# Transformer block stack: gated FFNs, windowed differential attention, delta-rule layer

A Trainium2 kernel in raw Bass, and a series of changes to it. Each change is traced through the code, then its result is given.

The kernel keeps the activations in `X` and runs feed-forward layers, a windowed differential attention over 16 heads and a delta-rule layer, each engine with its own program and explicit semaphores. In attention every head has `NT` = 8 token tiles, and the running tile number is `n = NT * h + t`. The tensor engine makes scores, transposes and products in PSUM banks; the vector engine masks, subtracts and normalises; the scalar engine does the exponentials, the relu and the copies out of PSUM; GpSimd finishes the rotary sums. The stages of one tile are spread over several slots, so each engine works on different tiles in one slot. Most buffers have two halves picked by `t % 2`, and counts such as `sc_done`, `ex_done`, `pt_done` and `ot_copied` guard their reuse.

## The inputs

The reference program's inputs, by name, type and shape:

~~~text
L0_attn_x: float32 [1, 1024, 256]
L0_attn_Wq: float32 [256, 2048]
L0_attn_Wk: float32 [256, 512]
L0_attn_Wv: float32 [256, 512]
L0_attn_Wo: float32 [2048, 256]
L0_attn_lam: float32 [16]
L0_ffn_gate_w: float32 [704, 256]
L0_ffn_up_w: float32 [704, 256]
L0_ffn_down_w: float32 [256, 704]
L0_ffn_gate_s: float32 [704]
L0_ffn_up_s: float32 [704]
L0_ffn_down_s: float32 [256]
L1_attn_Wq: float32 [256, 2048]
L1_attn_Wk: float32 [256, 2048]
L1_attn_Wv: float32 [256, 2048]
L1_attn_conv_q: float32 [2048, 4]
L1_attn_conv_k: float32 [2048, 4]
L1_attn_conv_v: float32 [2048, 4]
L1_attn_A_log: float32 [1, 1, 16, 1]
L1_attn_Wfa: float32 [256, 128]
L1_attn_Wfb: float32 [128, 2048]
L1_attn_dt_bias: float32 [2048]
L1_attn_Wb: float32 [256, 16]
L1_attn_Wga: float32 [256, 128]
L1_attn_Wgb: float32 [128, 2048]
L1_attn_norm_w: float32 [128]
L1_attn_Wo: float32 [2048, 256]
L1_ffn_lut: float32 [16]
L1_ffn_gate_idx: int32 [688, 256]
L1_ffn_up_idx: int32 [688, 256]
L1_ffn_down_idx: int32 [256, 688]
~~~

## The kernel

This version passes the check below. Parts that the changes do not touch are left out, as marked.

~~~python
from contextlib import ExitStack
import concourse.bass as bass
from concourse import mybir
F32 = mybir.dt.float32
I32 = mybir.dt.int32
ALU = mybir.AluOpType
ACT = mybir.ActivationFunctionType
P = 128
S = 1024
D = 256
NT = S // P
KC = D // P
HALF = S // 2
H = 16
G = 4
WIN = 64
WK = P + WIN
F0 = 704
F1 = 688
MT = 6
LUTN = 16
LN_EPS = 1e-5
SCALE0 = 1.0 / 8.0
LEVELS = 7
C_GS, C_US, C_LUT, C_LAM, C_NW, C_END = 0, 6, 12, 28, 44, 45
UP1 = 2 * KC * F1
LW = (UP1 + MT * D) // 2
W_Q, W_K, W_V, W_F, W_G, W_C, W_DT, W_AL, W_END = 0, 256, 512, 768, 896, 1024, 1036, 1037, 1038
def wait(eng, sem, value):
    if isinstance(value, int) and value <= 0:
        return
    eng.wait_ge(sem, value)
class Arena:
    def __init__(self, whole, start=0):
        self.whole, self.at = whole, start
    def take(self, *shape, dt=F32):
        n = 1
        for s in shape:
            n *= s
        cols = n if dt in (F32, I32) else -(-n // 4)
        ap = self.whole[:, self.at:self.at + cols]
        self.at += cols
        assert self.at <= self.whole.shape[1], self.at
        if dt != F32:
            ap = ap.bitcast(dt)
        if len(shape) > 1:
            names = "abcd"[:len(shape)]
            ap = ap.rearrange(f"p ({' '.join(names)}) -> p {' '.join(names)}",
                              **{n: s for n, s in zip(names, shape)})
        return ap
def inner(fw, m):
    return min(P, fw - m * P)
def macaron(nc, x_in, small, ident_in, f0_up, f0_down, f0_ds, rope_in, mask_in,
            a_wq, a_wkv, a_wo, f1_idx, d_w, d_fa, d_wb, a_dwo, sel_in, out, w1_dram, beta_dram, count=6):
    with ExitStack() as ctx:
        def sb(name, shape, dt=F32):
            return ctx.enter_context(nc.sbuf_tensor(name, shape, dt))
        def sem(name):
            return ctx.enter_context(nc.semaphore(name))
        bank = [ctx.enter_context(nc.psum_tensor(f"bank{i}", [P, HALF], F32)) for i in range(8)]
        X = sb("x", [P, NT, D])
        XT = sb("xt", [P, KC, S])
        SM = sb("small_vectors", [P, C_END])
        ident = sb("ident", [P, P])
        stats = sb("ln_stats", [P, NT, 6])
        mv = sb("ln_mean_var", [P, NT, 2])
        rstd = sb("ln_rstd", [P, NT])
        veps = sb("ln_var_eps", [P, NT])
        mhalf = sb("minus_half", [P, NT])
        arena = sb("arena", [P, 48300])
        A = Arena(arena)
        XN = A.take(NT, D)
        WU = A.take(2, KC, F0)
        WD = A.take(MT, D)
        WU1 = arena[:, NT * D:NT * D + 2 * KC * F1]
        WU1R = WU1.rearrange("p (w k f) -> p w k f", w=2, k=KC)
        DS = A.take(D)
        GT = A.take(2, HALF)
        HT = A.take(2, MT, HALF)
        YT = A.take(2, 2, D)
        IDX = A.take(LW, dt=I32)
# ... lines 82 to 84 left out
        OT = arena[:, top:].rearrange("p (h s) -> p h s", h=H)
        WKV = arena[:, top + (H - 2) * S:].rearrange("p (k n) -> p k n", k=KC)
        WO = arena[:, 0:H * D].rearrange("p (h n) -> p h n", h=H)
        A = Arena(arena, H * D)
        YTR = arena[:, A.at:A.at + 2 * KC * HALF].rearrange("p (b n s) -> p b n s", b=2, n=KC)
        KZ = A.take(G, 2, WIN + S)
        COS = A.take(S)
        SIN = A.take(S)
        MASK = A.take(2, WK)
        VV = A.take(NT, G * P)
        VLO = A.take(NT, G * P)
        QT = A.take(2, S)
        RA = A.take(S)
        RB = A.take(S)
        WQ = A.take(2, KC, P)
        SMK = A.take(2, 2, WK)
        EX = A.take(2, 2, WK)
        DF = A.take(2, WK)
        DR = A.take(2, WK)
        PT = A.take(2, 2, P)
        ON = A.take(2, P)
        NMX = A.take(2, 2)
        ES = A.take(4, 2)
        CF = A.take(2, 2)
        DSUM = A.take(2, 1)
        DN = A.take(2, 2)
        assert A.at <= top, A.at
        A = Arena(arena)
        KD_WO = A.take(2, 2, D)
        DW = A.take(2, W_END)
        EPS6 = A.take(1)
        SQJ = A.take(P)
        FA = A.take(KC, 2 * P)
        WB = A.take(KC, H)
        FT = A.take(2, S)
        BROW = A.take(S)
        BTOK = A.take(NT, H)
        BB = A.take(2, S)
        RAW = A.take(3, 4 + S)
        CT = A.take(3, S)
        ZZ = A.take(S)
        ZC = A.take(S)
        GG = A.take(S)
        TT = A.take(S)
        KQ = A.take(2, 2, S)
        KL = A.take(2, S)
        TC = A.take(2, NT)
        MB = A.take(2, NT, 2, P)
        YY = A.take(2, NT, P)
        XX = A.take(NT, P)
        PM = A.take(NT, P)
        VB = A.take(2, NT, P)
        KT = A.take(2, NT, P)
        SG = A.take(2, S)
        SS = A.take(P)
        RR = A.take(2, P)
        DL = A.take(2, P)
        OO = A.take(NT, P)
        ONM = A.take(NT, P)
        OP = A.take(2, S)
        YACC = A.take(KC, S)
        SSQ = A.take(2, NT)
        MSQ = A.take(2, NT)
        RM = A.take(3, NT)
        AL = A.take(2, 2)
        ONES = A.take(P)
        MK = A.take(2 * LEVELS * P // 2 + P, dt=I32)
        MKU = MK[:, 0:LEVELS * 64].rearrange("p (l n) -> p l n", l=LEVELS)
        MKL = MK[:, LEVELS * 64:2 * LEVELS * 64].rearrange("p (l n) -> p l n", l=LEVELS)
        MKD = MK[:, 2 * LEVELS * 64:]
# ... lines 155 to 169 left out
        rp_done, rope_read, rope_sum = sem("rope_proj"), sem("rope_read"), sem("rope_sum")
        sc_done, sc_masked, ex_done, cf1, cf2 = sem("scores"), sem("masked"), sem("exp"), sem("cf1"), sem("cf2")
        df_done, relu_done, den1, den2 = sem("diff"), sem("relu"), sem("den1"), sem("den2")
        pt_done, pt_copied, pv_done, on_done = sem("pt"), sem("pt_copied"), sem("pv"), sem("on")
        ot_done, ot_copied = sem("ot"), sem("ot_copied")
# ... lines 175 to 195 left out
        block = ctx.enter_context(nc.Block())
        def delta_rule_slots(eng, slot):
            slot(None, 0, 1, 0)
            for h in range(3):
                slot(h, h + 1, h % 2, h // 2)
            with eng.Fori(0, H // 4 - 1) as i:
                for r in range(3, 7):
                    slot(4 * i + r, 4 * i + r + 1, r % 2, r // 2 % 2)
            slot(H - 1, None, 1, 1)
        @block.sync
        def _(sp):
            for hf in range(2):
                sp.dma_start(X[:, 4 * hf:4 * hf + 4, :], x_v[:, 4 * hf:4 * hf + 4, :]).then_inc(x_in_sem[hf], 16)
            sp.dma_start(SM[:], small).then_inc(const_loaded, 16)
            sp.dma_start(ident[:], ident_in).then_inc(const_loaded, 16)
            def load_ffn(f):
                up, down = (f0_up, f0_down) if f < 2 else (w1_dram[:, 0:UP1], w1_dram[:, UP1:])
                sp.dma_start(WU1 if f >= 2 else WU, up).then_inc(w_loaded, 16)
                sp.dma_start(WD, down).then_inc(w_loaded, 16)
# ... lines 215 to 219 left out
                def head(n, par):
                    sp.dma_start(DW[:, par], d_w[n]).then_inc(dr_w[par], 16)
                    sp.dma_start(BB[:, par], beta_dram.rearrange("h (a s) -> h a s", a=1)[n].broadcast_to([P, S])).then_inc(dr_bb[par], 16)
                def pair(m, par):
                    sp.dma_start(KD_WO[:, par], a_dwo[m]).then_inc(dr_wo[par], 16)
# ... lines 225 to 230 left out
                def next_head(n, par):
                    sp.wait_ge(kq0_ready, n - 1)
                    head(n, par)
# ... lines 234 to 282 left out
        def _(pe):
# ... lines 284 to 291 left out
            def ffn_up(f, u, hf, tiles):
                fw = F0 if f < 2 else F1
                wait(pe, xt_ready, 2 * (2 * u + hf + 1))
                for m in tiles:
                    n = (2 * f + hf) * MT + m
                    rows = inner(fw, m)
                    wait(pe, silu_done, n - 1)
                    wait(pe, h_done, n - 1)
                    for w, done in ((0, gate_done), (1, up_done)):
                        for k in range(KC):
                            last = pe.matmul(bank[2 * w + n % 2][0:rows, :],
                                             (WU if f < 2 else WU1R)[:, w, k, m * P:m * P + rows],
                                             XT[:, k, hf * HALF:(hf + 1) * HALF], start=(k == 0), stop=(k == KC - 1))
                        last.then_inc(done, 1)
            def ffn_down(f, hf):
# ... lines 307 to 309 left out
                for pair in range(2):
# ... lines 311 to 314 left out
                    for j in range(2):
                        t = 2 * pair + j
                        for m in range(MT):
                            rows = inner(fw, m)
                            last = pe.matmul(bank[4 + pair][:, j * D:(j + 1) * D], HT[0:rows, hf, m, t * P:(t + 1) * P],
                                             WD[0:rows, m, :], start=(m == 0), stop=(m == MT - 1))
                    last.then_inc(down_done, 1)
            def ffn(f, u):
# ... lines 323 to 331 left out
            def attention():
# ... lines 333 to 349 left out
                def project(h, par, load):
                    pe.wait_ge(at_wq[par], load)
                    for hf in range(2):
                        pe.wait_ge(rope_read, 2 * (G + h) - 1 + hf)
                        for k in range(KC):
                            last = pe.matmul(bank[6 + hf][:], WQ[:, par, k, :], XT[:, k, hf * HALF:(hf + 1) * HALF],
                                             start=(k == 0), stop=(k == KC - 1))
                        last.then_inc(rp_done, 1)
                def scores(h, par, t, g):
                    n = NT * h + t
                    if t == 0:
                        pe.wait_ge(rope_sum, 2 * G + h + 1)
                    wait(pe, sc_masked, n - 1)
                    pe.matmul(bank[t % 2][:, 0:2 * WK].rearrange("p (a k) -> p a k", a=2), QT[:, par, t * P:(t + 1) * P],
                              KZ[:, g, :, t * P:t * P + WK], start=True, stop=True).then_inc(sc_done, 1)
                def turn(h, t):
                    n = NT * h + t
                    pe.wait_ge(const_loaded, 32)
                    pe.wait_ge(relu_done, n + 1)
                    wait(pe, pt_copied, n - 1)
                    b = bank[2 + t % 2]
                    pe.transpose(b[:, P:2 * P], DR[:, t % 2, WIN:WK], ident[:])
                    pe.transpose(b[0:WIN, 0:P], DR[:, t % 2, 0:WIN], ident[:]).then_inc(pt_done, 1)
                def weigh(h, t, g):
                    n = NT * h + t
                    pe.wait_ge(pt_copied, n + 1)
                    wait(pe, on_done, n)
                    pe_v = VV[:, t, :].rearrange("p (g d) -> p g d", g=G)[:, g, :]
                    last = pe.matmul(bank[4][:, 0:P], PT[:, t % 2, 1, :], pe_v, start=True, stop=(t == 0))
                    if t > 0:
                        lo = VLO[0:WIN, t - 1, :].rearrange("p (g d) -> p g d", g=G)[:, g, :]
                        last = pe.matmul(bank[4][:, 0:P], PT[0:WIN, t % 2, 0, :], lo, start=False, stop=True)
                    last.then_inc(pv_done, 1)
                def turn_out(h, t):
                    n = NT * h + t
                    pe.wait_ge(on_done, n + 1)
                    wait(pe, ot_copied, n)
                    pe.transpose(bank[5][:, 0:P], ON[:, t % 2, :], ident[:]).then_inc(ot_done, 1)
                def slot(h, par, t, first):
                    scores(h, par, t, h // G)
                    for lag, stage in ((2, turn), (3, weigh), (4, turn_out)):
                        if t >= lag:
                            a, b = h, t - lag
                        elif not first:
                            a, b = h - 1, t - lag + NT
                        else:
                            continue
                        if stage is weigh:
                            stage(a, b, a // G)
                        else:
                            stage(a, b)
                project(0, 0, 16)
                pe.wait_ge(v_lo, 16)
                for par in range(2):
                    for t in range(NT):
                        slot(par, par, t, par == 0)
                        if t == 3:
                            project(par + 1, 1 - par, 16 * (1 + par))
                with pe.Fori(1, H // 2 - 1) as i:
                    for par in range(2):
                        for t in range(NT):
                            slot(2 * i + par, par, t, False)
                            if t == 3:
                                project(2 * i + par + 1, 1 - par, i * 16 + 16 + 16 * par)
                for par in range(2):
                    for t in range(NT):
                        slot(H - 2 + par, par, t, False)
                        if t == 3 and par == 0:
                            project(H - 1, 1, 16 * (H // 2))
                for t in range(NT, NT + 4):
                    if t - 2 < NT:
                        turn(H - 1, t - 2)
                    if t - 3 < NT:
                        weigh(H - 1, t - 3, G - 1)
                    turn_out(H - 1, t - 4)
            def project_out(a, u, ots):
                pe.wait_ge(wo_loaded, 16 * (a + 1))
                for hf in range(2):
                    for m in range(KC):
                        wait(pe, wo_copied, 4 * a + 2 * hf + m - 1)
                        if hf == 0 and m == 0:
                            pe.wait_ge(ots[0], ots[1])
                        for h in range(H):
                            last = pe.matmul(bank[m][:], WO[:, h, m * P:(m + 1) * P], OT[:, h, hf * HALF:(hf + 1) * HALF],
                                             start=(h == 0), stop=(h == H - 1))
                        last.then_inc(wo_done, 1)
                for hf in range(2):
                    pe.wait_ge(wo_copied, 4 * a + 2 * hf + 2)
                    for pair in range(2):
                        if hf:
                            pe.wait_ge(x_ready, 4 * u + pair + 1)
                        for j in range(2):
                            for m in range(KC):
                                last = pe.transpose(bank[2 + pair][:, j * D + m * P:j * D + (m + 1) * P],
                                                    YTR[:, hf, m, (2 * pair + j) * P:(2 * pair + j + 1) * P], ident[:])
                        last.then_inc(wo_turned, 1)
            def use(b, before):
                wait(pe, free[b], before)
# ... lines 448 to 468 left out
            def dr_piece(n, par, j):
# ... lines 470 to 478 left out
                else:
                    w = (j - 6) // 2
                    last = pe.matmul(bank[b][:], DW[:, par, W_F + w * P:W_F + (w + 1) * P], FT[:, w, rhs], start=True, stop=True)
                last.then_inc(full[b], 1)
            def dr_norms(n, par):
                for hf in range(2):
                    use(hf, n * (16 - hf) + 5)
                    pe.wait_ge(sq_ready, 2 * n + 2)
                    pe.matmul(bank[hf][:], ONES, RAW[:, 1, 4 + hf * HALF:4 + (hf + 1) * HALF], start=True,
                              stop=True).then_inc(full[hf], 1)
                use(0, 16 * n + 6)
                for t in range(NT):
                    last = pe.matmul(bank[0][:, t:t + 1], RAW[:, 0, 4 + t * P:4 + (t + 1) * P], ONES[:, 0:1], start=True, stop=True)
                last.then_inc(full[0], 1)
                for gr in range(2):
# ... lines 494 to 499 left out
            def dr_level(n, par, lv, gr):
# ... lines 501 to 510 left out
                for t in range(4):
# ... lines 512 to 517 left out
                    if lv >= 0:
                        o = o.rearrange("p (w b s) -> p w b s", w=2, s=s)
                    last = pe.matmul(o, KL[:, par, c * P:(c + 1) * P], rhs, start=True, stop=True)
                last.then_inc(full[gr], 1)
            def dr_turn_level0(n, par, gr):
# ... lines 523 to 528 left out
            def dr_left(n, par, lv, gr):
# ... lines 530 to 534 left out
                for t in range(4):
                    c = 4 * gr + t
                    last = pe.matmul(bank[b][:, t * P:(t + 1) * P], MB[:, par, c, 0, :], XX[:, c, :], start=True, stop=True)
                last.then_inc(full[b], 1)
            def dr_right(n, par, lv, gr):
# ... lines 540 to 578 left out
            def dr_predict(h, par, c):
                use(3, 8 * h + 7 * (h + 1) + c)
                if c:
                    use(2, 7 * h + 7 * (h + 1) + c - 1)
                    pe.wait_ge(free[5], 7 * h + 6 * (h + 1) + c)
                    pe.matmul(bank[2][:, 0:P], KQ[:, par, 0, c * P:(c + 1) * P], SS, start=True, stop=True).then_inc(full[2], 1)
                    pe.matmul(bank[3][:, 0:P], KQ[:, par, 1, c * P:(c + 1) * P], SS, start=True, stop=False)
            def dr_solve(h, par, c):
# ... lines 587 to 589 left out
                r = RR[:, c % 2, :] if c else VB[:, par, 0, :]
                pe.matmul(bank[4][:, 0:P], YY[:, par, c, :], r, start=True, stop=True).then_inc(full[4], 1)
            def dr_update(h, par, c):
                pe.wait_ge(free[4], 8 * h + 6 * (h + 1) + c + 1)
                if c < NT - 1:
                    use(5, 7 * h + 6 * (h + 1) + c)
                    pe.matmul(bank[5][:, 0:P], KT[:, par, c, :], DL[:, c % 2, :], start=True, stop=True).then_inc(full[5], 1)
                pe.matmul(bank[3][:, 0:P], MB[:, par, c, 1, :], DL[:, c % 2, :], start=(c == 0), stop=True).then_inc(full[3], 1)
            def dr_turn_out(h):
                pe.wait_ge(on_ready, h + 1)
# ... lines 600 to 604 left out
            def dr_slot(h, n, par, q):
                for c in range(NT):
                    if h is not None:
                        dr_predict(h, par, c)
                    if n is not None:
                        dr_piece(n, 1 - par, c)
                    if h is not None:
                        dr_solve(h, par, c)
                    if n is not None and c >= 6:
                        dr_piece(n, 1 - par, c + 2)
                    if h is not None:
                        dr_update(h, par, c)
                if n is not None:
                    dr_norms(n, 1 - par)
                if h is not None:
                    dr_turn_out(h)
                    if par == 1:
                        pe.wait_ge(dr_wo[q], dr_wo_count(h, q))
                        dr_project_pair(h, q)
                if n is not None:
                    dr_levels(n, 1 - par)
            def dr_wo_count(h, q):
                return 4 * (h - 1 - 2 * q) + 16
# ... lines 628 to 667 left out
        def _(act):
# ... lines 669 to 673 left out
            def silu(f, hf, tiles):
                fw = F0 if f < 2 else F1
                for m in tiles:
                    n = (2 * f + hf) * MT + m
                    rows = inner(fw, m)
                    act.wait_ge(gate_done, n + 1)
                    wait(act, h_done, n - 1)
                    scale = SM[0:rows, C_GS + m:C_GS + m + 1] if f < 2 else 1.0
                    act.activation(GT[0:rows, n % 2, :], bank[n % 2][0:rows, :], ACT.Silu, scale=scale).then_inc(silu_done, 1)
            def ffn(f, u):
                silu(f, 0, range(MT))
# ... lines 685 to 688 left out
            def attention():
                ln_copy(1, 1)
                for t in range(NT):
                    act.wait_ge(v_done, t + 1)
                    act.copy(VV[:, t, :], bank[4 + t % 2][:]).then_inc(v_copied, 1)
                def exps(h, t):
                    n = NT * h + t
                    par = t % 2
                    act.wait_ge(sc_masked, n + 1)
                    wait(act, df_done, n - 1)
                    wait(act, den1, n - 3)
                    e = EX[:, t % 2, :, :]
                    for a in range(2):
                        last = act.activation(e[:, a, :], SMK[:, t % 2, a, :], ACT.Exp, bias=NMX[:, t % 2, a:a + 1],
                                              scale=-1.0, accum_out=ES[:, t % 4, a:a + 1])
                    last.then_inc(ex_done, 1)
                def relu(h, t):
                    n = NT * h + t
                    act.wait_ge(df_done, n + 1)
                    wait(act, pt_done, n - 1)
                    wait(act, den1, n - 1)
                    act.activation(DR[:, t % 2, :], DF[:, t % 2, :], ACT.Relu, scale=-1.0,
                                   accum_out=DSUM[:, t % 2, 0:1]).then_inc(relu_done, 1)
                def pt_copy(h, t):
                    n = NT * h + t
                    act.wait_ge(pt_done, n + 1)
                    wait(act, pv_done, n - 1)
                    b = bank[2 + t % 2]
                    act.copy(PT[0:WIN, t % 2, 0, :], b[0:WIN, 0:P])
                    act.copy(PT[:, t % 2, 1, :], b[:, P:2 * P]).then_inc(pt_copied, 1)
                def ot_copy(h, t):
                    n = NT * h + t
                    act.wait_ge(ot_done, n + 1)
                    act.copy(OT[:, h, t * P:(t + 1) * P], bank[5][:, 0:P]).then_inc(ot_copied, 1)
                def slot(h, t, first):
                    exps(h, t)
                    for lag, stage in ((1, relu), (2, pt_copy), (4, ot_copy)):
                        if t >= lag:
                            stage(h, t - lag)
                        elif not first:
                            stage(h - 1, t - lag + NT)
                for par in range(2):
                    for t in range(NT):
                        slot(par, t, par == 0)
                with act.Fori(1, H // 2) as i:
                    for par in range(2):
                        for t in range(NT):
                            slot(2 * i + par, t, False)
                relu(H - 1, NT - 1)
                for t in range(NT - 2, NT):
                    pt_copy(H - 1, t)
                for t in range(NT - 4, NT):
                    ot_copy(H - 1, t)
            def wo_copy(a):
                for n in range(4):
                    act.wait_ge(wo_done, 4 * a + n + 1)
                    act.copy(YTR[:, n // 2, n % 2, :], bank[n % 2][:]).then_inc(wo_copied, 1)
            def dr_prelude():
                ln_copy(4, 1)
                for j in range(4):
                    act.wait_ge(f_done, j + 1)
                    last = act.copy(FT[:, j // 2, (j % 2) * HALF:(j % 2 + 1) * HALF], bank[j][:])
# ... lines 751 to 764 left out
            def dr_gate_in(n, par, hf):
                act.wait_ge(full[hf], n * (16 - hf) + 4)
                act.activation(ZZ[:, hf * HALF:(hf + 1) * HALF], bank[hf][:], ACT.Identity,
                               bias=DW[:, par, W_DT:W_DT + 1]).then_inc(free[hf], 1)
            def dr_silu(n, x):
                act.wait_ge(conv_step, 9 * n + 3 * x + 3)
                act.activation(CT[:, x], CT[:, x], ACT.Silu).then_inc(silu_ready, 1)
            def dr_squares(n):
                act.wait_ge(silu_ready, 3 * n + 2)
                for x in range(2):
                    act.activation(RAW[:, x, 4:], CT[:, x], ACT.Square).then_inc(sq_ready, 1)
            def dr_out_gate(n, par, hf):
                act.wait_ge(full[hf], n * (16 - hf) + 5)
                act.activation(SG[:, par, hf * HALF:(hf + 1) * HALF], bank[hf][:], ACT.Sigmoid).then_inc(free[hf], 1)
# ... lines 779 to 801 left out
            def dr_keys(n, par):
                for gr in range(2):
                    act.wait_ge(full[6], 4 * n + gr + 1)
                    act.copy(KT[:, par, 4 * gr:4 * gr + 4, :], bank[6][:].rearrange("p (c k) -> p c k", c=4)).then_inc(free[6], 1)
            def dr_delta(h, c):
                act.wait_ge(full[4], 8 * h + 6 * (h + 1) + c + 1)
                act.copy(DL[:, c % 2, :], bank[4][:, 0:P]).then_inc(free[4], 1)
            def dr_output(h, par, c):
                act.wait_ge(full[3], 8 * h + 7 * (h + 1) + c + 1)
                act.copy(OO[:, c, :], bank[3][:, 0:P])
                act.activation(SQJ, bank[3][:, 0:P], ACT.Square, accum_out=MSQ[:, par, c:c + 1]).then_inc(free[3], 1)
            def dr_slot(h, n, par, q):
                for c in range(NT):
                    if h is not None:
                        dr_delta(h, c)
                    if n is not None:
                        if c < 6:
                            dr_raw(n, 1 - par, c)
                        else:
                            dr_gate_in(n, 1 - par, c - 6)
                    if h is not None:
                        dr_output(h, par, c)
                    if n is not None and c in (4, 6):
                        dr_silu(n, c // 2 - 2)
                if n is not None:
                    dr_silu(n, 2)
                    dr_squares(n)
# ... lines 829 to 835 left out
            def delta_rule():
                dr_prelude()
                act.wait_ge(dr_set, 1)
                delta_rule_slots(act, dr_slot)
# ... lines 840 to 856 left out
        def _(pool):
            def ln_rsqrt(u, hf):
                pool.wait_ge(ln_eps, 2 * u + hf + 1)
                ts = slice(4 * hf, 4 * hf + 4)
                pool.tensor_tensor(rstd[:, ts], veps[:, ts], mhalf[:, ts], ALU.pow).then_inc(ln_rstd, 1)
            def attention():
                def rope_k(g):
                    pool.wait_ge(rope_read, 2 * g + 2)
                    for a in range(2):
                        r = slice(64 * a, 64 * a + 64)
                        pool.tensor_tensor(KZ[r, g, a, WIN:], RA[r], RB[r], ALU.add).then_inc(rope_sum, 1)
                def rope_q(h, par):
                    pool.wait_ge(rope_read, 2 * (G + h) + 2)
                    wait(pool, sc_done, NT * (h - 1))
                    pool.tensor_tensor(QT[:, par], RA, RB, ALU.add).then_inc(rope_sum, 1)
                pool.wait_ge(at_zero, 1)
                for g in range(G):
                    rope_k(g)
                for h in range(2):
                    rope_q(h, h)
                with pool.Fori(1, H // 2) as i:
                    for par in range(2):
                        rope_q(2 * i + par, par)
            def dr_slot(h, n, par, q):
                if h is not None:
                    pool.wait_ge(rm2, h + 1)
                    pool.tensor_tensor(RM[:, 2], RM[:, 1], mhalf[:], ALU.pow).then_inc(rm_ready, 1)
                if n is not None:
                    pool.wait_ge(gate_ready, n + 1)
                    pool.wait_ge(silu_ready, 3 * n + 1)
                    pool.tensor_tensor(KQ[:, 1 - par, 1], CT[:, 0], GG, ALU.mult).then_inc(kq1_ready, 1)
            def delta_rule():
                delta_rule_slots(pool, dr_slot)
            pool.memset(mhalf[:], -0.5).then_inc(consts_set, 1)
            pool.wait_ge(consts_set, 1)
            ln_rsqrt(0, 0)
            ln_rsqrt(0, 1)
            if count > 1:
                ln_rsqrt(1, 0)
                ln_rsqrt(1, 1)
            if count > 1:
                attention()
            if count > 2:
                ln_rsqrt(2, 0)
                ln_rsqrt(2, 1)
            for u in range(3, count):
                if u == 5:
                    delta_rule()
                ln_rsqrt(u, 0)
                ln_rsqrt(u, 1)
            if count == 5:
                delta_rule()
        @block.vector
        def _(dve):
# ... lines 911 to 932 left out
            def ffn_hidden(f, hf, tiles):
                fw = F0 if f < 2 else F1
                wait(dve, down_done, 2 * (2 * (f - 1) + hf + 1) if f else 0)
                for m in tiles:
                    n = (2 * f + hf) * MT + m
                    rows = inner(fw, m)
                    dve.wait_ge(up_done, n + 1)
                    dve.wait_ge(silu_done, n + 1)
                    u, g = bank[2 + n % 2][0:rows, :], GT[0:rows, n % 2, :]
                    if f < 2:
                        last = dve.scalar_tensor_tensor(out=HT[0:rows, hf, m, :], in0=u,
                                                        scalar=SM[0:rows, C_US + m:C_US + m + 1], in1=g,
                                                        op0=ALU.mult, op1=ALU.mult)
                    else:
                        last = dve.tensor_tensor(HT[0:rows, hf, m, :], u, g, ALU.mult)
                    last.then_inc(h_done, 1)
            def ffn_add(f, u, hf):
# ... lines 950 to 1002 left out
            def attention():
# ... lines 1004 to 1009 left out
                def rope(j):
                    wait(dve, rope_sum, 2 * j if isinstance(j, int) and j < G else G + j)
                    for hf in range(2):
                        cs = slice(hf * HALF, (hf + 1) * HALF)
                        dve.wait_ge(rp_done, 2 * j + hf + 1)
                        b = bank[6 + hf]
                        dve.tensor_tensor(RA[:, cs], b[:], COS[:, cs], ALU.mult)
                        dve.tensor_tensor(RB[0:64, cs], b[64:P, :], SIN[64:P, cs], ALU.mult)
                        dve.tensor_tensor(RB[64:P, cs], b[0:64, :], SIN[0:64, cs], ALU.mult).then_inc(rope_read, 1)
                def mask(h, t):
                    n = NT * h + t
                    dve.wait_ge(at_const, 48)
                    dve.wait_ge(sc_done, n + 1)
                    wait(dve, ex_done, n - 1)
                    dve.nop(nofuse=True)
                    for a in range(2):
                        last = dve.tensor_tensor_reduce(SMK[:, t % 2, a, :], bank[t % 2][:, a * WK:(a + 1) * WK],
                                                        MASK[:, 0 if t == 0 else 1, :], -SCALE0, 3e38, ALU.add,
                                                        ALU.min, NMX[:, t % 2, a:a + 1])
                    last.then_inc(sc_masked, 1)
                def diff(h, t):
                    n = NT * h + t
                    dve.wait_ge(ex_done, n + 1)
                    s, c = ES[:, t % 4, :], CF[:, t % 2, :]
# ... lines 1034 to 1042 left out
                    dve.scalar_tensor_tensor(out=DF[:, t % 2, :], in0=e[:, 1, :], scalar=c[:, 1:2], in1=e[:, 0, :],
                                             op0=ALU.mult, op1=ALU.subtract).then_inc(df_done, 1)
                def denominator(h, t):
                    n = NT * h + t
                    dve.wait_ge(relu_done, n + 1)
# ... lines 1048 to 1051 left out
                    dve.wait_ge(den1, n + 1)
                    dve.reciprocal(d[:, 1:2], d[:, 0:1]).then_inc(den2, 1)
                def rows(h, t):
                    n = NT * h + t
                    dve.wait_ge(pv_done, n + 1)
                    dve.wait_ge(den2, n + 1)
                    wait(dve, ot_done, n - 1)
                    dve.tensor_scalar(ON[:, t % 2, :], bank[4][:, 0:P], DN[:, t % 2, 1:2], None,
                                      ALU.mult).then_inc(on_done, 1)
                def slot(h, t, first):
                    mask(h, t)
                    for lag, stage in ((1, diff), (2, denominator), (3, rows)):
                        if t >= lag:
                            stage(h, t - lag)
                        elif not first:
                            stage(h - 1, t - lag + NT)
                for j in range(G + 1):
                    rope(j)
                for par in range(2):
                    for t in range(NT):
                        slot(par, t, par == 0)
                        if t == 4:
                            rope(G + par + 1)
                with dve.Fori(1, H // 2 - 1) as i:
                    for par in range(2):
                        for t in range(NT):
                            slot(2 * i + par, t, False)
                            if t == 4:
                                rope(G + 2 * i + par + 1)
                for par in range(2):
                    for t in range(NT):
                        slot(H - 2 + par, t, False)
                        if t == 4 and par == 0:
                            rope(G + H - 1)
                for t in range(NT, NT + 3):
                    for lag, stage in ((1, diff), (2, denominator), (3, rows)):
                        if t - lag < NT:
                            stage(H - 1, t - lag)
            def add_out(a, u):
                for n in range(4):
                    dve.wait_ge(wo_turned, 4 * a + n + 1)
                    x = X[:, 2 * n:2 * n + 2, :]
                    dve.tensor_tensor(x, bank[2 + n % 2][:].rearrange("p (t d) -> p t d", t=2), x,
                                      ALU.add).then_inc(x_ready, 1)
            def dr_conv(n, par, x, j):
                if j == 0:
                    dve.wait_ge(free[0], 16 * n + x + 1)
# ... lines 1099 to 1104 left out
            def dr_rhs(h, par, c):
                dve.wait_ge(full[2], 7 * h + 7 * (h + 1) + c)
                dve.tensor_tensor(RR[:, c % 2, :], VB[:, par, c, :], bank[2][:, 0:P], ALU.subtract).then_inc(free[2], 1)
# ... lines 1108 to 1159 left out
            def dr_select(n, par, lv, gr):
# ... lines 1161 to 1165 left out
                if lv < 0:
                    out = MB[:, par, 4 * gr:4 * gr + 4, 1, :]
                    dve.nop(nofuse=True)
                    dve.copy_predicated(out, MKD.rearrange("p (a k) -> p a k", a=1).broadcast_to([P, 4, P]),
                                        bank[gr][:].rearrange("p (c k) -> p c k", c=4)).then_inc(free[gr], 1)
                    return
                dve.wait_ge(free[gr], n * (16 - gr) + 8 - gr + lv + 1)
                if lv == 1:
                    dve.wait_ge(y0_ready, 2 * n + gr + 1)
                s = 1 << lv
                out = MB[:, par, 4 * gr:4 * gr + 4].rearrange("p c w (b r s) -> p (c w) b r s", r=2, s=s)[:, :, :, 1, :]
                mask = MKU[:, lv, :].rearrange("p (a b s) -> p a b s", a=1, s=s).broadcast_to([P, 8, 64 // s, s])
                dve.nop(nofuse=True)
                dve.copy_predicated(out, mask, bank[gr][:].rearrange("p (c b s) -> p c b s", c=8, s=s)).then_inc(free[gr], 1)
            def dr_advance(n, par, lv, gr):
                s = 1 << lv
                cs = slice(gr * HALF, (gr + 1) * HALF)
                nb = HALF // s
                src = GG if lv == 0 else TT[:, S - 2 * (S >> lv):]
                t = src[:, gr * nb:gr * nb + nb].rearrange("p (b r a) -> p b r a", r=2, a=1)
                if lv == LEVELS - 1:
                    new = TC[:, par, 4 * gr:4 * gr + 4]
                else:
                    at = S - 2 * (S >> (lv + 1)) + gr * nb // 2
                    new = TT[:, at:at + nb // 2]
                if lv:
                    dve.wait_ge(t_step, 2 * LEVELS * n + 2 * (lv - 1) + gr + 1)
                    dve.wait_ge(kq_step, 2 * LEVELS * n + 2 * (lv - 1) + gr + 1)
                kq = KQ[:, par, :, cs].rearrange("p w (b r s) -> p w b r s", r=2, s=s)[:, :, :, 1, :]
                left = t[:, :, 0, :].rearrange("p (w b) a -> p w b a", w=1).broadcast_to([P, 2, nb // 2, s])
                dve.tensor_tensor(kq, kq, left, ALU.mult)
                kl = KL[:, par, cs].rearrange("p (b r s) -> p b r s", r=2, s=s)[:, :, 0, :]
                dve.tensor_tensor(kl, kl, t[:, :, 1, :].broadcast_to([P, nb // 2, s]), ALU.mult).then_inc(kq_step, 1)
                dve.tensor_tensor(new, t[:, :, 0, 0], t[:, :, 1, 0], ALU.mult).then_inc(t_step, 1)
# ... lines 1200 to 1207 left out
            def dr_merge(n, par, lv, gr):
# ... lines 1209 to 1214 left out
                if lv < LEVELS - 1:
                    x = XX[:, cg, :].rearrange("p c (b r s) -> p c b r s", r=2, s=s)[:, :, :, 0, :]
                    mask = MKL[:, lv, :].rearrange("p (a b s) -> p a b s", a=1, s=s).broadcast_to([P, 4, 64 // s, s])
                    if lv == 1:
                        dve.wait_ge(free[2 + gr], n * (7, 8)[gr] + 7 * n + 1)
                    else:
                        dve.wait_ge(x_sel, 2 * (LEVELS - 2) * n + 2 * (lv - 2) + gr + 1)
                    dve.nop(nofuse=True)
                    dve.copy_predicated(x, mask, prod[:, :, 0]).then_inc(x_sel, 1)
                y = YY[:, par, cg, :].rearrange("p c (b r s) -> p c b r s", r=2, s=s)[:, :, :, 1, :]
                mask = MKU[:, lv, :].rearrange("p (a b s) -> p a b s", a=1, s=s).broadcast_to([P, 4, 64 // s, s])
                dve.wait_ge(dr_const, 48)
                if lv == 1:
                    dve.wait_ge(y0_ready, 2 * n + gr + 1)
                else:
                    dve.wait_ge(free[b], n * (8, 7)[gr] + 6 * n + lv - 1)
                dve.nop(nofuse=True)
                dve.copy_predicated(y, mask, prod[:, :, 1]).then_inc(free[b], 1)
            def dr_slot(h, n, par, q):
                p = 1 - par
                convs = {(2, 0): (0, 0), (2, 1): (0, 1), (3, 0): (0, 2), (4, 0): (1, 0), (4, 1): (1, 1), (5, 0): (1, 2),
                         (6, 0): (2, 0), (6, 1): (2, 1), (7, 0): (2, 2)}
                for c in range(NT):
                    if h is not None and c:
                        dr_rhs(h, par, c)
                    if n is not None and (c, 0) in convs:
                        dr_conv(n, p, *convs[c, 0])
                    if h is not None and c < NT - 1:
                        dr_state(h, par, c)
                    if n is not None and (c, 1) in convs:
                        dr_conv(n, p, *convs[c, 1])
                if n is not None:
                    dve.wait_ge(free[0], 16 * n + 4)
                    dve.wait_ge(free[1], 15 * n + 4)
                    dve.tensor_scalar(ZC, ZZ, 40.0, None, ALU.min).then_inc(zc_ready, 1)
                if h is not None:
                    dr_row_stats(h, par)
                    dr_rows(h)
                if n is not None:
                    dr_operands(n, p)
                if h is not None:
                    dr_gated(h, par)
                    if par == 1:
                        dr_add(h)
                if n is not None:
                    for gr in range(2):
                        dr_select(n, p, -1, gr)
# ... lines 1262 to 1334 left out
def lay_out(a):
    import numpy as np
    f32 = np.float32
    rope, mask = tables()
    def rows(w):
        return np.ascontiguousarray(w.reshape(-1, P, w.shape[1]).transpose(1, 0, 2))
    def column(v):
        return np.concatenate([v, np.zeros(MT * P - v.size, v.dtype)]).reshape(MT, P).T
    def padded(w):
        return rows(np.concatenate([w, np.zeros((MT * P - w.shape[0], w.shape[1]), w.dtype)]))
    def every(v):
        return np.broadcast_to(v, (P, v.size))
    def heads(w, n):
        return np.ascontiguousarray(w.reshape(KC, P, n, P).transpose(2, 1, 0, 3))
# ... lines 1349 to 1371 left out
def kernel(**inputs):
# ... lines 1373 to 1377 left out
    aps = {name: nc.dram_tensor(name, v.shape, mybir.dt.from_np(v.dtype), kind="ExternalInput").ap()
           for name, v in arrays.items()}
    out = nc.dram_tensor("out_0_dram", (1, S, D), F32, kind="ExternalOutput").ap()
    w1 = nc.dram_tensor("w1_scratch", (P, 2 * LW), F32, kind="Internal").ap()
    beta = nc.dram_tensor("beta_scratch", (H, S), F32, kind="Internal").ap()
# ... lines 1383 to 1386 left out
~~~

## The check

Each version is built for the chip and then run in the instruction-level simulator with its race detector on. The run must end, and the outputs must be finite and agree with the reference within bounds. A version can fail by a data race (a PSUM bank conflict among them), a semaphore race, a deadlock, NaN or inf, wrong values, a read of memory that it has not written, or a refusal by the build. The simulator fills memory that was never written with NaN and refuses most reads of bytes that still belong to an earlier tile.

## Change 1, to the kernel above

~~~diff
--- before.py
+++ after.py
@@ -21,6 +21,8 @@
 LUTN = 16
 LN_EPS = 1e-5
 SCALE0 = 1.0 / 8.0
+LAG_DIFF, LAG_RELU, LAG_TURN, LAG_PT = 1, 1, 2, 2
+LAG_DEN, LAG_WEIGH, LAG_ROWS, LAG_TURN_OUT, LAG_OT = 2, 3, 3, 4, 4
 LEVELS = 7
 C_GS, C_US, C_LUT, C_LAM, C_NW, C_END = 0, 6, 12, 28, 44, 45
 UP1 = 2 * KC * F1
@@ -67,6 +69,7 @@
         rstd = sb("ln_rstd", [P, NT])
         veps = sb("ln_var_eps", [P, NT])
         mhalf = sb("minus_half", [P, NT])
+        TICK = sb("tick", [1, 32])
         arena = sb("arena", [P, 48300])
         A = Arena(arena)
         XN = A.take(NT, D)
@@ -202,6 +205,14 @@
                 for r in range(3, 7):
                     slot(4 * i + r, 4 * i + r + 1, r % 2, r // 2 % 2)
             slot(H - 1, None, 1, 1)
+        def staggered(h, t, stages, first=False):
+            for lag, stage in stages:
+                if t >= NT and t - lag >= NT:
+                    continue
+                if t >= lag:
+                    stage(h, t - lag)
+                elif not first:
+                    stage(h - 1, t - lag + NT)
         @block.sync
         def _(sp):
             for hf in range(2):
@@ -386,18 +397,8 @@
                     wait(pe, ot_copied, n)
                     pe.transpose(bank[5][:, 0:P], ON[:, t % 2, :], ident[:]).then_inc(ot_done, 1)
                 def slot(h, par, t, first):
-                    scores(h, par, t, h // G)
-                    for lag, stage in ((2, turn), (3, weigh), (4, turn_out)):
-                        if t >= lag:
-                            a, b = h, t - lag
-                        elif not first:
-                            a, b = h - 1, t - lag + NT
-                        else:
-                            continue
-                        if stage is weigh:
-                            stage(a, b, a // G)
-                        else:
-                            stage(a, b)
+                    staggered(h, t, [(0, lambda h, t: scores(h, par, t, h // G))] + LATER_PE, first)
+                LATER_PE = [(LAG_TURN, turn), (LAG_WEIGH, lambda h, t: weigh(h, t, h // G)), (LAG_TURN_OUT, turn_out)]
                 project(0, 0, 16)
                 pe.wait_ge(v_lo, 16)
                 for par in range(2):
@@ -416,12 +417,8 @@
                         slot(H - 2 + par, par, t, False)
                         if t == 3 and par == 0:
                             project(H - 1, 1, 16 * (H // 2))
-                for t in range(NT, NT + 4):
-                    if t - 2 < NT:
-                        turn(H - 1, t - 2)
-                    if t - 3 < NT:
-                        weigh(H - 1, t - 3, G - 1)
-                    turn_out(H - 1, t - 4)
+                for t in range(NT, NT + LAG_TURN_OUT):
+                    staggered(H - 1, t, LATER_PE)
             def project_out(a, u, ots):
                 pe.wait_ge(wo_loaded, 16 * (a + 1))
                 for hf in range(2):
@@ -720,13 +717,9 @@
                     n = NT * h + t
                     act.wait_ge(ot_done, n + 1)
                     act.copy(OT[:, h, t * P:(t + 1) * P], bank[5][:, 0:P]).then_inc(ot_copied, 1)
+                stages = [(0, exps), (LAG_RELU, relu), (LAG_PT, pt_copy), (LAG_OT, ot_copy)]
                 def slot(h, t, first):
-                    exps(h, t)
-                    for lag, stage in ((1, relu), (2, pt_copy), (4, ot_copy)):
-                        if t >= lag:
-                            stage(h, t - lag)
-                        elif not first:
-                            stage(h - 1, t - lag + NT)
+                    staggered(h, t, stages, first)
                 for par in range(2):
                     for t in range(NT):
                         slot(par, t, par == 0)
@@ -734,11 +727,8 @@
                     for par in range(2):
                         for t in range(NT):
                             slot(2 * i + par, t, False)
-                relu(H - 1, NT - 1)
-                for t in range(NT - 2, NT):
-                    pt_copy(H - 1, t)
-                for t in range(NT - 4, NT):
-                    ot_copy(H - 1, t)
+                for t in range(NT, NT + LAG_OT):
+                    staggered(H - 1, t, stages)
             def wo_copy(a):
                 for n in range(4):
                     act.wait_ge(wo_done, 4 * a + n + 1)
@@ -1021,7 +1011,7 @@
                     dve.wait_ge(at_const, 48)
                     dve.wait_ge(sc_done, n + 1)
                     wait(dve, ex_done, n - 1)
-                    dve.nop(nofuse=True)
+                    dve.memset(TICK[:], 0.0)
                     for a in range(2):
                         last = dve.tensor_tensor_reduce(SMK[:, t % 2, a, :], bank[t % 2][:, a * WK:(a + 1) * WK],
                                                         MASK[:, 0 if t == 0 else 1, :], -SCALE0, 3e38, ALU.add,
@@ -1058,13 +1048,9 @@
                     wait(dve, ot_done, n - 1)
                     dve.tensor_scalar(ON[:, t % 2, :], bank[4][:, 0:P], DN[:, t % 2, 1:2], None,
                                       ALU.mult).then_inc(on_done, 1)
+                stages = [(0, mask), (LAG_DIFF, diff), (LAG_DEN, denominator), (LAG_ROWS, rows)]
                 def slot(h, t, first):
-                    mask(h, t)
-                    for lag, stage in ((1, diff), (2, denominator), (3, rows)):
-                        if t >= lag:
-                            stage(h, t - lag)
-                        elif not first:
-                            stage(h - 1, t - lag + NT)
+                    staggered(h, t, stages, first)
                 for j in range(G + 1):
                     rope(j)
                 for par in range(2):
@@ -1083,10 +1069,8 @@
                         slot(H - 2 + par, t, False)
                         if t == 4 and par == 0:
                             rope(G + H - 1)
-                for t in range(NT, NT + 3):
-                    for lag, stage in ((1, diff), (2, denominator), (3, rows)):
-                        if t - lag < NT:
-                            stage(H - 1, t - lag)
+                for t in range(NT, NT + LAG_ROWS):
+                    staggered(H - 1, t, stages)
             def add_out(a, u):
                 for n in range(4):
                     dve.wait_ge(wo_turned, 4 * a + n + 1)
~~~

The attention pipeline's hand-written slots and drain loops are replaced by a shared `staggered` helper driven by lag constants, and the `nop` in `mask` becomes a `memset` of the whole new `TICK` buffer. Two things are to be checked: whether successive `memset` writes to the same `TICK` bytes are ordered, and whether the interleaved `pt_copy` and `ot_copy` drain matches what `turn` and `turn_out` wait for.

`dve.memset(TICK[:], 0.0)` writes all 32 elements of `TICK` in every `mask`. In `mask(0, 1)`, n is 1. Its `at_const` wait asks for the same 48 as in `mask(0, 0)`, `wait(dve, ex_done, n - 1)` has value 0 and emits nothing, and `sc_done` must reach 2. That count comes from `scores(0, 1)`, whose `wait(pe, sc_masked, n - 1)` is also 0. `scores(0, 0)` waited for `rope_sum` 9, which reaches back only to `rope(4)`, ahead of the first memset.

So no wait shows the first memset complete when the second writes the same bytes. The Trainium skill's page "VectorE: DVE Perf Modes" calls the flush between ops a start-to-start gap, not a visibility fence. Both store 0.0, so a chip would be unharmed; the detector still counts a race.

The scalar drain issues `relu` 7, `pt_copy` 6, `ot_copy` 4, `pt_copy` 7, then `ot_copy` 5 to 7. `turn_out` 4 precedes `turn` 7 on the tensor engine, so this order proceeds. The race comes earlier, at head 0's second tile.

Verdict: it fails with a data race.

Result: the version failed with a data race.

~~~text
RaceCondition: Single-core race (core 0)
WRITE(tick) without proper synchronization with prior op WRITE(tick) which is DVE instruction #169, but this WRITE is only synchronized with DVE instructions through #168.
Prior Instruction I-10058 : DVE Memset wait:S[scores]>=1 out=[dt.float32@tick_set:[[32, 1], [1, 32]]] mode=Const constant=0 
Current Instruction I-10063 : DVE Memset wait:S[scores]>=2 out=[dt.float32@tick_set:[[32, 1], [1, 32]]] mode=Const constant=0 
~~~

## Change 2, to the kernel above

~~~diff
--- before.py
+++ after.py
@@ -21,6 +21,8 @@
 LUTN = 16
 LN_EPS = 1e-5
 SCALE0 = 1.0 / 8.0
+LAG_DIFF, LAG_RELU, LAG_TURN, LAG_PT = 1, 1, 2, 2
+LAG_DEN, LAG_WEIGH, LAG_ROWS, LAG_TURN_OUT, LAG_OT = 2, 3, 3, 4, 4
 LEVELS = 7
 C_GS, C_US, C_LUT, C_LAM, C_NW, C_END = 0, 6, 12, 28, 44, 45
 UP1 = 2 * KC * F1
@@ -67,6 +69,7 @@
         rstd = sb("ln_rstd", [P, NT])
         veps = sb("ln_var_eps", [P, NT])
         mhalf = sb("minus_half", [P, NT])
+        TICK = sb("tick", [1, 32])
         arena = sb("arena", [P, 48300])
         A = Arena(arena)
         XN = A.take(NT, D)
@@ -202,6 +205,14 @@
                 for r in range(3, 7):
                     slot(4 * i + r, 4 * i + r + 1, r % 2, r // 2 % 2)
             slot(H - 1, None, 1, 1)
+        def staggered(h, t, stages, first=False):
+            for lag, stage in stages:
+                if t >= NT and t - lag >= NT:
+                    continue
+                if t >= lag:
+                    stage(h, t - lag)
+                elif not first:
+                    stage(h - 1, t - lag + NT)
         @block.sync
         def _(sp):
             for hf in range(2):
@@ -386,18 +397,8 @@
                     wait(pe, ot_copied, n)
                     pe.transpose(bank[5][:, 0:P], ON[:, t % 2, :], ident[:]).then_inc(ot_done, 1)
                 def slot(h, par, t, first):
-                    scores(h, par, t, h // G)
-                    for lag, stage in ((2, turn), (3, weigh), (4, turn_out)):
-                        if t >= lag:
-                            a, b = h, t - lag
-                        elif not first:
-                            a, b = h - 1, t - lag + NT
-                        else:
-                            continue
-                        if stage is weigh:
-                            stage(a, b, a // G)
-                        else:
-                            stage(a, b)
+                    staggered(h, t, [(0, lambda h, t: scores(h, par, t, h // G))] + LATER_PE, first)
+                LATER_PE = [(LAG_TURN, turn), (LAG_WEIGH, lambda h, t: weigh(h, t, h // G)), (LAG_TURN_OUT, turn_out)]
                 project(0, 0, 16)
                 pe.wait_ge(v_lo, 16)
                 for par in range(2):
@@ -416,12 +417,8 @@
                         slot(H - 2 + par, par, t, False)
                         if t == 3 and par == 0:
                             project(H - 1, 1, 16 * (H // 2))
-                for t in range(NT, NT + 4):
-                    if t - 2 < NT:
-                        turn(H - 1, t - 2)
-                    if t - 3 < NT:
-                        weigh(H - 1, t - 3, G - 1)
-                    turn_out(H - 1, t - 4)
+                for t in range(NT, NT + LAG_TURN_OUT):
+                    staggered(H - 1, t, LATER_PE)
             def project_out(a, u, ots):
                 pe.wait_ge(wo_loaded, 16 * (a + 1))
                 for hf in range(2):
@@ -720,13 +717,9 @@
                     n = NT * h + t
                     act.wait_ge(ot_done, n + 1)
                     act.copy(OT[:, h, t * P:(t + 1) * P], bank[5][:, 0:P]).then_inc(ot_copied, 1)
+                stages = [(0, exps), (LAG_RELU, relu), (LAG_PT, pt_copy), (LAG_OT, ot_copy)]
                 def slot(h, t, first):
-                    exps(h, t)
-                    for lag, stage in ((1, relu), (2, pt_copy), (4, ot_copy)):
-                        if t >= lag:
-                            stage(h, t - lag)
-                        elif not first:
-                            stage(h - 1, t - lag + NT)
+                    staggered(h, t, stages, first)
                 for par in range(2):
                     for t in range(NT):
                         slot(par, t, par == 0)
@@ -734,11 +727,8 @@
                     for par in range(2):
                         for t in range(NT):
                             slot(2 * i + par, t, False)
-                relu(H - 1, NT - 1)
-                for t in range(NT - 2, NT):
-                    pt_copy(H - 1, t)
-                for t in range(NT - 4, NT):
-                    ot_copy(H - 1, t)
+                for t in range(NT, NT + LAG_OT):
+                    staggered(H - 1, t, stages)
             def wo_copy(a):
                 for n in range(4):
                     act.wait_ge(wo_done, 4 * a + n + 1)
@@ -1021,7 +1011,7 @@
                     dve.wait_ge(at_const, 48)
                     dve.wait_ge(sc_done, n + 1)
                     wait(dve, ex_done, n - 1)
-                    dve.nop(nofuse=True)
+                    dve.memset(TICK[:, t % 4:t % 4 + 1], 0.0)
                     for a in range(2):
                         last = dve.tensor_tensor_reduce(SMK[:, t % 2, a, :], bank[t % 2][:, a * WK:(a + 1) * WK],
                                                         MASK[:, 0 if t == 0 else 1, :], -SCALE0, 3e38, ALU.add,
~~~

The tensor and scalar engines' attention slots and drains move to a `staggered` helper, and `mask` replaces its `nop` with a `memset` of one `TICK` column chosen by `t % 4`. Two things are to be checked: whether the new scalar-engine drain order can always proceed against `pt_done` and `ot_done`, and whether each `TICK` column's previous write is ordered before the next one.

For head 15 the scalar drain runs t = 8 to 11 and issues `relu` 7, `pt_copy` 6, `ot_copy` 4; `pt_copy` 7, `ot_copy` 5; `ot_copy` 6; `ot_copy` 7. The tensor drain issues `turn` 6, `weigh` 5, `turn_out` 4; `turn` 7, `weigh` 6, `turn_out` 5; `weigh` 7, `turn_out` 6; `turn_out` 7. `ot_copy` 4 needs `ot_done` 125 from `turn_out` 4, which needs `ot_copied` 124 and `on_done` 125, both raised from ordinary slots. `pt_copy` 7 needs `turn` 7, which asks for `relu_done` 128 and `pt_copied` 126. `turn_out` 5 asks for `ot_copied` 125, from `ot_copy` 4. `weigh` 6 asks for `pt_copied` 127 from `pt_copy` 6 and for `on_done` 126 from `rows` 5, in the vector drain's first step. None of these suppliers stands behind the call it feeds, so the drain proceeds.

`NT` is 8, so `t % 4` equals n modulo 4, and a column was last written in tile n - 4. `wait(dve, ex_done, n - 1)` passes after `exps` of tile n - 2, which waited for `sc_masked` n - 1, raised by the second reduce of `mask` n - 2. That reduce stands behind memset n - 4 in the vector queue, a strict FIFO. The first reuse, n = 4, waits for `ex_done` 3. Each column's writes are ordered.

Verdict: it passes the check.

Result: the version passed the check.

## Change 3, on top of change 2

~~~diff
--- before.py
+++ after.py
@@ -1048,13 +1048,9 @@
                     wait(dve, ot_done, n - 1)
                     dve.tensor_scalar(ON[:, t % 2, :], bank[4][:, 0:P], DN[:, t % 2, 1:2], None,
                                       ALU.mult).then_inc(on_done, 1)
+                stages = [(0, mask), (LAG_DIFF, diff), (LAG_DEN, denominator), (LAG_ROWS, rows)]
                 def slot(h, t, first):
-                    mask(h, t)
-                    for lag, stage in ((1, diff), (2, denominator), (3, rows)):
-                        if t >= lag:
-                            stage(h, t - lag)
-                        elif not first:
-                            stage(h - 1, t - lag + NT)
+                    staggered(h, t, stages, first)
                 for j in range(G + 1):
                     rope(j)
                 for par in range(2):
@@ -1073,10 +1069,8 @@
                         slot(H - 2 + par, t, False)
                         if t == 4 and par == 0:
                             rope(G + H - 1)
-                for t in range(NT, NT + 3):
-                    for lag, stage in ((1, diff), (2, denominator), (3, rows)):
-                        if t - lag < NT:
-                            stage(H - 1, t - lag)
+                for t in range(NT, NT + LAG_ROWS):
+                    staggered(H - 1, t, stages)
             def add_out(a, u):
                 for n in range(4):
                     dve.wait_ge(wo_turned, 4 * a + n + 1)
~~~

The vector engine's attention slots and final drain now go through `staggered` with a `stages` list of `mask`, `diff`, `denominator` and `rows`. Two things are to be checked: whether the drain runs exactly the remaining `diff`, `denominator` and `rows` calls and no `mask`, and whether each slot keeps the stage order and head index that the `ex_done`, `relu_done` and `pv_done` counts assume.

The drain covers t = 8, 9 and 10, since `LAG_ROWS` is 3, and `staggered` skips a stage when `t - lag >= NT`. At t = 8 `mask` has lag 0 and 8 - 0 is not below 8, so it is skipped; `diff` 7, `denominator` 6 and `rows` 5 run. At t = 9 `denominator` 7 and `rows` 6 run, and at t = 10 `rows` 7. These are the six calls that the eight slots of head 15 leave over. `rows` 7 brings `on_done` to 128, the count `turn_out` of that tile asks for.

In a slot the list order is `mask`, `diff`, `denominator`, `rows`. In head 1 at t = 0, `mask(1, 0)` is followed by `diff(0, 7)`, `denominator(0, 6)` and `rows(0, 5)`, because `stage(h - 1, t - lag + NT)` steps the head back. They ask for `ex_done` 8, `relu_done` 7 and `pv_done` 6. The scalar engine raises the first two one slot earlier, and `weigh(0, 5)` raises the third. In head 0 `first` drops the calls with t below the lag. Head and order both agree with the counts.

Verdict: it passes the check.

Result: the version passed the check.
